# A change to a kernel

A Trainium2 kernel in raw Bass. Each change is traced through the code before it is run; then its result is given, and at the end why.

## The inputs

The reference program's inputs, by name, type and shape:

~~~text
x: float32 [3125, 96]
src: int32 [100000]
dst: int32 [100000]
edge_attr_16: float32 [100000, 16]
L0_gnn_bias1: float32 [96]
L0_gnn_bias2: float32 [96]
L0_gnn_gamma: float32 [96]
L0_gnn_beta: float32 [96]
L1_gnn_W_self1: float32 [96, 96]
L1_gnn_W_neigh1: float32 [96, 96]
L1_gnn_b1: float32 [96]
L1_gnn_W_self2: float32 [96, 96]
L1_gnn_W_neigh2: float32 [96, 96]
L1_gnn_b2: float32 [96]
L2_gnn_W1: float32 [96, 96]
L2_gnn_att_src1: float32 [96]
L2_gnn_att_dst1: float32 [96]
L2_gnn_b1: float32 [96]
L2_gnn_W2: float32 [96, 96]
L2_gnn_att_src2: float32 [96]
L2_gnn_att_dst2: float32 [96]
L2_gnn_b2: float32 [96]
L2_gnn_gn_weight: float32 [96]
L2_gnn_gn_bias: float32 [96]
L2_gnn_gn_mean_scale: float32 [96]
~~~

## The kernel

This version passes the check below. Parts that the changes do not touch are left out, as marked.

~~~python
from collections import namedtuple
from contextlib import ExitStack, contextmanager
import concourse.bass as bass
# ... lines 4 to 9 stand in the diff
P = 128
N = 3125
E = 100000
C = 96
NT = -(-N // P)
NP = NT * P
# ... lines 16 to 18 left out
EP, EF = 125, E // 125
EVEN = EP // 16 * 16
SRC_TILE = 0xF80
W = 17
NW = -(-N // W)
WT = 5
WE = WT * P
DIVIDE, SHIFT = 241, 12
SPAN = 3
KEYS = E + WE
CODES = NT * W
HALF = 0.5
PLACES = ((0, 0, 6), (1, 2, 10), (3, 9, 17), (2, 6, 15), (4, 13, 17))
BATCHES = [b for b, lo, hi in PLACES]
FROM = [lo * NT for b, lo, hi in PLACES]
WIDE = [(hi - lo) * NT for b, lo, hi in PLACES]
EVEN_WIDE = [n + n % 2 for n in WIDE]
# ... lines 36 to 50 stand in the diff
CENTRED = 3
class Chain:
    def __init__(self, eng, sem):
        self.eng, self.sem, self.n, self.reg, self.per = eng, sem, 0, None, 0
    def value(self):
        return self.n if self.reg is None else self.reg * self.per + self.n
    def __call__(self, ins):
        ins.then_inc(self.sem, 1)
        self.n += 1
        self.eng.wait_ge(self.sem, self.value())
    def lag(self, ins):
        ins.then_inc(self.sem, 1)
        self.n += 1
        self.eng.wait_ge(self.sem, self.value() - 1)
# ... lines 65 to 67 left out
    def all(self):
        self.eng.wait_ge(self.sem, self.value())
# ... lines 70 to 74 left out
def semaphores(nc, k, phase, names):
    held = namedtuple(phase, names)(*[nc.alloc_semaphore(f"{phase}_{n}") for n in names.split()])
# ... lines 77 to 85 left out
def pieces(array):
    return (array[0:EVEN * EF].rearrange("(p f) -> p f", p=EVEN),
            array[EVEN * EF:E].rearrange("(p f) -> p f", p=EP - EVEN))
def centre_rows(nc, k, dve, g, centred):
    return dve.tensor_tensor(tiles(k.H, g), tiles(k.X, g), across(group(k.mean0, g)), ALU.subtract).then_inc(centred, 1)
def value_rows(nc, k, dve, g, value):
# ... lines 92 to 113 stand in the diff
    rows_iota = sb("rows_iota", [P, P], F16)
    codes_iota = sb("codes_iota", [P, CODES + 2], F16)
    bound = sb("bound", [P, NW], F16)
    hot_row = sb("hot_row", [P, OCT * WT, P], F16)
    hot_rows = [hot_row, k.h_memory[:, :].bitcast(F16).rearrange("p (n q) -> p n q", q=P)]
    hot_early = sb("hot_early", [P, 2, OCT, EVEN_WIDE[EARLY_BATCH]], F16)
    hot_code = sb("hot_code", [P, 2, len(ALIKE) * QUAD, WIDE[ALIKE[0]]], F16)
    hot_middle = sb("hot_middle", [P, 2, OCT, EVEN_WIDE[MIDDLE]], F16)
    hot_last = sb("hot_last", [P, 2, QUAD, WIDE[BY_DISTANCE]], F16)
    negative = sb("negative", [P, 2, MOST], F32)
    distance = sb("distance", [P, 2, QUAD, WIDE[BY_DISTANCE]], F16)
    node_stats = sb("node_stats", [P, NT, 6], F32)
    part_sum = sb("part_sum", [P, NT], F32)
    zeros = sb("zeros", [P, P], F16)
    per_edge = sb("per_edge", [P, P], F16)
    base_i = sb("base_i", [P, 1], I32)
# ... lines 130 to 136 stand in the diff
    dst_scaled, row_f, code_f = (early(t, F32, EF) for t in range(4, 7))
    below = k.ADJ[0:EP, 7, 0:SPAN * NW].rearrange("p (r w) -> p r w", r=SPAN)
    later = k.ADJ[0:EP, 8, 0:SPAN * EF].rearrange("p (r f) -> p r f", r=SPAN)
    pads = k.ADJ[0:1, 9, 0:4 * WE].bitcast(F32).rearrange("p (e n) -> p e n", e=2)
# ... lines 141 to 147 stand in the diff
        sem("scaled_ready"), sem("rows_ready"), sem("rows_f_ready"), sem("codes_ready"))
    below_ready, count_ready, starts_ready = sem("below_ready"), sem("count_ready"), sem("starts_ready")
    window_in = [sem(f"window_in{n}") for n in range(len(LOADS))]
    keys_turned, keys_unpacked = sem("keys_turned"), sem("keys_unpacked")
    rows_hot, early_hot, codes_hot, middle_hot = sem("rows_hot"), sem("early_hot"), sem("codes_hot"), sem("middle_hot")
# ... lines 153 to 163 left out
    key_writes = 16 * 5
    octs = NW // OCT
    odd_last = max(o for o in range(octs) if o % 2)
    def unit_of(at, half):
        return UNITS.index((at, half))
    def quads(load):
        return range(FIRST[load] // QUAD, FIRST[load + 1] // QUAD)
# ... lines 171 to 175 left out
    g_code = window_keys[0:EP, :, :].rearrange("p a b -> p (a b)")[:, 0:EF]
    g_row_f = hot_row[0:EP, 2 * WT:, :].rearrange("p a b -> p (a b)")[:, 0:2 * EF].bitcast(F32)
    g_row = unpacked[0:EP, :, :, :, :].rearrange("p a b c e -> p (a b c e)")[:, 0:EF]
    g_hot_row = [hot_row[0:EP, b * WT:(b + 1) * WT, :] for b in range(2)]
    g_hot_code = [at.rearrange("p a n c -> p (a n c)")[0:EP, 0:WT * CODES].rearrange("p (j c) -> p j c", j=WT)
                  for at in (hot_code[:, :, :, :], hot_middle[:, :, :, :])]
    @block.sync
    def _(sp):
        for part, array in zip((dst[0:EVEN, :], dst[EVEN:EP, :]), pieces(d.dst)):
            sp.dma_start(part, array).then_inc(dst_in, 16)
        sp.wait_ge(pads_ready, 2)
        sp.dma_start(d.keys[:, E:KEYS], pads).then_inc(keys_out, 16)
        sp.wait_ge(x_pad, 1)
        for g in range(NG):
            full = min((g + 1) * G, NT - 1)
            sp.dma_start(k.X[:, g * G:full, :], d.x[g * G * P:full * P, :].rearrange("(t p) f -> p t f", p=P)).then_inc(x_in, 16)
        sp.dma_start(k.X[0:LAST, NT - 1, :], d.x[(NT - 1) * P:N, :]).then_inc(x_in, 16)
# ... lines 193 to 206 stand in the diff
        with sp.If(again):
            sp.dma_start(g_row_f, d.keys[0, 0:E].rearrange("(p f) -> p f", p=EP)).then_inc(g_keys_in, 16)
            sp.dma_start(g_code, d.keys[1, 0:E].rearrange("(p f) -> p f", p=EP)).then_inc(g_keys_in, 16)
            sp.wait_ge(g_keys_in, 32)
    @block.gpsimd
    def _(pool):
        chain = Chain(pool, pool_chain)
        pool.iota(bound[:, :], pattern=[[1, NW]], base=0, channel_multiplier=0,
                  allow_small_or_imprecise_dtypes=True).then_inc(iotas, 1)
        chain(pool.memset(k.ident[:, :], 0.0))
        pool.affine_select(out=k.ident[:, :], in_=k.ident[:, :], compare_op=ALU.not_equal, fill=1.0,
                           base=0, pattern=[[-1, P]], channel_multiplier=1).then_inc(idents, 1)
        pool.iota(own[:, :], pattern=[[CODES * OCT, MOST // OCT], [0, len(UNITS)], [CODES, QUAD]], base=0,
                  channel_multiplier=0, allow_small_or_imprecise_dtypes=True).then_inc(iotas, 1)
        pool.iota(rows_iota[:, :], pattern=[[1, P]], base=0, channel_multiplier=0,
                  allow_small_or_imprecise_dtypes=True).then_inc(iotas, 1)
        chain(pool.iota(codes_iota[:, :], pattern=[[1, CODES + 2]], base=0, channel_multiplier=0,
                        allow_small_or_imprecise_dtypes=True))
        pool.tensor_scalar(codes_iota[:, :], codes_iota[:, :], HALF, None, ALU.mult).then_inc(iotas, 1)
        pool.wait_ge(idents, 1)
        pool.tensor_copy(k.ident_h[:, :], k.ident[:, :]).then_inc(idents, 1)
        pool.tensor_scalar(k.loops_h[:, :], k.ident[:, :], UNIT, None, ALU.mult)
        pool.tensor_scalar(per_edge[:, :], k.ident[:, :], 1 / UNIT, None, ALU.mult)
        pool.memset(zeros[:, :], 0.0).then_inc(idents, 1)
        pool.wait_ge(iotas, 4)
        by_unit = own[:, :].rearrange("p (o u w) -> p o u w", u=len(UNITS), w=QUAD)
# ... lines 233 to 238 stand in the diff
        dve.memset(pads[:, 0, :], -1.0).then_inc(pads_ready, 1)
        dve.memset(pads[:, 1, :], HALF * NT * (N + P)).then_inc(pads_ready, 1)
        dve.memset(k.X[:, NT - 1, :], 0.0).then_inc(x_pad, 1)
# ... lines 242 to 247 stand in the diff
        for r in range(SPAN):
            chain.later(dve.tensor_scalar(bases[0:EP, r:r + 1], base_i[0:EP, :], float(r), None, ALU.add))
            chain.later(dve.tensor_scalar(edges[0:EP, r:r + 1], base_i[0:EP, :], float(r), HALF * NT * W, ALU.add, ALU.mult))
        dve.wait_ge(src_in, 32)
# ... lines 252 to 256 left out
        for r in range(1, SPAN):
            chain.later(dve.tensor_scalar(later[:, r, :], dst_scaled, edges[0:EP, r:r + 1], None, ALU.is_ge, ALU.add,
                                          accum_out=beyond[0:EP, r:r + 1]))
        chain.all()
        chain.later(dve.tensor_scalar(within[0:EP, 0:1], beyond[0:EP, 1:2], -1.0, float(EF), ALU.mult, ALU.add))
        chain.later(dve.tensor_copy(within[0:EP, 2:3], beyond[0:EP, 2:3]))
        chain(dve.tensor_tensor(within[0:EP, 1:2], beyond[0:EP, 1:2], beyond[0:EP, 2:3], ALU.subtract))
        dve.wait_ge(iotas, 1)
        for r in range(SPAN):
            dve.tensor_scalar(below[:, r, :], bound[0:EP, :], bases[0:EP, r:r + 1], within[0:EP, r:r + 1], ALU.is_gt,
# ... lines 267 to 275 stand in the diff
        dve.wait_ge(own_ready, len(UNITS))
        def unpack(load):
            n = LOADS[load] * WT
            keys = keys_ps[:, 0:2 * n].rearrange("p (n e) -> p n e", e=2)
            dve.wait_ge(keys_turned, load + 1)
            chain.later(dve.tensor_copy(unpacked[:, load % 2, 0, 0:n, :], keys[:, :, 0:1].to_broadcast([P, n, 2])))
            chain(nc.vector.scalar_tensor_tensor(out=unpacked[:, load % 2, 1, 0:n, :], in0=keys[:, :, 1:2].to_broadcast([P, n, 2]),
                                                 scalar=HALF * CODES * FIRST[load],
                                                 in1=own[:, 0:n].unsqueeze(2).to_broadcast([P, n, 2]),
                                                 op0=ALU.subtract, op1=ALU.subtract))
            last = unpacked[:, load % 2, 1, 0:n, 0].rearrange("p (o n) -> p o n", n=OCT * WT)[:, :, unit_of(BY_DISTANCE, 0) * QUAD:]
            dve.tensor_scalar(negative[:, load % 2, 0:LOADS[load]].rearrange("p (o w) -> p o w", w=OCT), last,
                              -1.0, None, ALU.mult).then_inc(keys_unpacked, 1)
        def equal(out, iota, keys, n, wide):
            return dve.tensor_tensor(out.rearrange("p n (a b) -> p n a b", b=2),
                                     iota[:, 0:wide].rearrange("p (a b) -> p a b", b=2).unsqueeze(1)
                                     .to_broadcast([P, n, wide // 2, 2]),
                                     keys.unsqueeze(2).to_broadcast([P, n, wide // 2, 2]), ALU.is_equal)
        def rows(load, o):
            at = (o - FIRST[load] // OCT) * OCT * WT
# ... lines 296 to 298 left out
        def codes(load, q):
            n = len(ALIKE) * QUAD
            at = (q // 2 - FIRST[load] // OCT) * OCT * WT + unit_of(ALIKE[0], q % 2) * QUAD
# ... lines 302 to 305 left out
        def both_quads(load, o, batch, into, done):
            at = (o - FIRST[load] // OCT) * OCT * WT + unit_of(batch, 0) * QUAD
            equal(into[:, o % 2, :, :], codes_iota, unpacked[:, load % 2, 1, at:at + OCT, :], OCT,
                  EVEN_WIDE[batch]).then_inc(done, 1)
        unpack(0)
        for load in range(len(LOADS)):
            for o in range(FIRST[load] // OCT, FIRST[load + 1] // OCT):
                rows(load, o)
# ... lines 314 to 316 left out
                if 2 * o == unpack_after(load) and load + 1 < len(LOADS):
                    unpack(load + 1)
                codes(load, 2 * o + 1)
                if 2 * o + 1 == unpack_after(load) and load + 1 < len(LOADS):
# ... lines 321 to 327 left out
        chain(nc.vector.scalar_tensor_tensor(out=part_sum[:, :], in0=part_sum[:, :], scalar=C / 4, in1=part_sum[:, :],
                                             op0=ALU.mult, op1=ALU.mult))
# ... lines 330 to 334 left out
        def degrees():
            return dve.tensor_reduce(k.out_deg[:, :], degree_ps[:, 0:CODES].rearrange("p (t w) -> p t w", w=W), axis=AX, op=ALU.add)
# ... lines 337 to 344 left out
        chain(dve.tensor_reduce(total[:, :], total_ps, axis=AX, op=ALU.add))
        dve.tensor_scalar(missed, total[:, :], float(E), None, ALU.is_lt).then_inc(flag_ready, 1)
# ... lines 347 to 351 left out
        again = dve.value_load(missed, min_val=0, max_val=1)
        with dve.If(again):
# ... lines 354 to 357 left out
            with dve.Fori(0, NW) as w:
# ... lines 359 to 362 left out
                with dve.Fori(0, batches // 2) as r:
                    for b in range(2):
                        dve.wait_ge(g_counted, w * batches + r * 2 + (b + 1))
                        dve.tensor_tensor(g_hot_row[b], rows_iota[0:EP, :].unsqueeze(1).to_broadcast([EP, WT, P]),
                                          g_row[:, bass.ds(r * 2 * WT + b * WT, WT)].unsqueeze(2).to_broadcast([EP, WT, P]),
                                          ALU.is_equal)
                        chain.all()
                        for j in range(WT):
                            last = dve.tensor_scalar(g_hot_code[b][:, j, :], codes_iota[0:EP, 0:CODES],
                                                     g_code[:, bass.ds(r * 2 * WT + (b * WT + j), 1)], None, ALU.is_equal)
                        last.then_inc(g_hot_ready, 1)
            chain.end(NW)
# ... lines 375 to 381 left out
            dve.wait_ge(g_centred, 1)
            value_rows(nc, k, dve, 0, valued)
            dve.wait_ge(valued, 2)
    @block.tensor
    def _(pe):
        def keep_busy(times):
            for _ in range(times):
# ... lines 389 to 403 stand in the diff
            for at, b in enumerate(BATCHES):
                first, second = unit_of(at, 0), unit_of(at, 1)
                last = nc.tensor.transpose(out[:, :, first:second + 1:second - first, :], window_keys[0:rows, load % 2, b * P:(b + 1) * P], k.ident[0:rows, 0:rows])
            last.then_inc(keys_turned, 1)
        def pair(q, half):
            p = 2 * q + half
            if p >= HELD:
                pe.wait_ge(stored, p - HELD + 1)
# ... lines 412 to 414 left out
            for at in range(WT):
# ... lines 416 to 421 left out
                for i in range(2):
# ... lines 423 to 425 left out
                    elif at in ALIKE:
                        code = hot_code[:, q % 2, ALIKE.index(at) * QUAD + w, :]
# ... lines 428 to 431 left out
                    last = nc.tensor.matmul(counts[:, 2 * (p % HELD) + i, FROM[at]:FROM[at] + WIDE[at]],
                                            hot_rows[o % 2][:, unit_of(at, q % 2) * QUAD + w, :], code,
                                            start=at == 0, stop=at == WT - 1, skip_group_check=True)
            last.then_inc(counted, 1)
        def degree(p):
            pe.wait_ge(stored, p + 1)
            for i in range(2):
                at = (2 * p + i) * W
                last = nc.tensor.matmul(degree_ps[:, 0:CODES], per_edge[:, :], k.ADJ[:, :, at:at + W],
                                        start=p == 0 and i == 0, stop=p == PAIRS - 1 and i == 1)
            return last
        turn(0)
        turn(1)
        for load in range(len(LOADS)):
            for q in quads(load):
                for half in range(2):
                    pair(q, half)
                    if 2 * q + half >= LATER:
                        degree(2 * q + half - LATER)
                if load and q == turn_after(load) and load + 1 < len(LOADS):
                    turn(load + 1)
        def stay_busy(times):
            for _ in range(times):
                nc.tensor.matmul(counts[:, 0, 0:P], k.ident_h[:, :], k.ident_h[:, :], start=True, stop=True)
# ... lines 456 to 460 left out
        nc.tensor.matmul(total_ps, k.ones[:, 0:1], k.out_deg[:, :], start=True, stop=True).then_inc(total_ready, 1)
        stay_busy(BUSY_TAIL)
        pe.wait_ge(flag_ready, 1)
        again = pe.value_load(missed, min_val=0, max_val=1)
        with pe.If(again):
            def clear(out, stop=False):
                return nc.tensor.matmul(out, zeros[:, :], codes_iota[:, 0:CODES], start=not stop, stop=stop)
            clear(degree_ps[:, 0:CODES])
            with pe.Fori(0, NW) as w:
                pe.wait_ge(g_stored, w + 1)
                clear(counts[:, 0, 0:CODES])
                with pe.Fori(0, batches // 2) as r:
                    for b in range(2):
                        pe.wait_ge(g_hot_ready, w * batches + r * 2 + (b + 1))
                        for j in range(WT):
                            last = nc.tensor.matmul(counts[:, 0, 0:CODES], g_hot_row[b][:, j, :], g_hot_code[b][:, j, :],
                                                    start=False, stop=False)
                        last.then_inc(g_counted, 1)
                clear(counts[:, 0, 0:CODES], stop=True).then_inc(g_window_done, 1)
                pe.wait_ge(g_stored, w + 2)
                nc.tensor.matmul(degree_ps[:, 0:CODES], per_edge[:, :], k.ADJ[:, :, bass.ds(w * W, W)], start=False,
                                 stop=False)
            clear(degree_ps[:, 0:CODES], stop=True).then_inc(g_degree_ready, 1)
    @block.scalar
    def _(act):
        for part, array in zip((src[0:EVEN, :], src[EVEN:EP, :]), pieces(d.src)):
            act.dma_start(part, array).then_inc(src_in, 16)
        act.preload_act_table(ACT.Copy)
        act.wait_ge(dst_in, 32)
        nc.scalar.activation(dst_scaled, dst, ACT.Copy, scale=HALF * NT).then_inc(scaled_ready, 1)
        act.wait_ge(rows_ready, 1)
        nc.scalar.activation(row_f, row_i, ACT.Copy).then_inc(rows_f_ready, 1)
# ... lines 493 to 507 stand in the diff
            act.wait_ge(keys_unpacked, load + 1)
            if q >= 2:
                act.wait_ge(last_hot, q - 1)
            for w in range(QUAD):
# ... lines 512 to 516 left out
            if q >= 2:
                act.wait_ge(counted, 2 * (q - 1))
            nc.scalar.activation(hot_last[:, q % 2, :, :], distance[:, q % 2, :, :], ACT.Relu, scale=-1 / HALF,
                                 bias=1.0).then_inc(last_hot, 1)
        of = [load for load in range(len(LOADS)) for q in quads(load)]
# ... lines 522 to 528 stand in the diff
            if p % 2 == 1 and p // 2 + 1 < len(of):
                one_hot(p // 2 + 1)
            act.wait_ge(counted, p + 1)
            nc.scalar.activation(k.ADJ[:, :, 2 * p * W:2 * (p + 1) * W].rearrange("p t (b o) -> p t b o", o=W),
                                 counts_of(2 * (p % HELD), 2), ACT.Copy, scale=UNIT).then_inc(stored, 1)
# ... lines 534 to 538 left out
        again = act.value_load(missed, min_val=0, max_val=1)
        with act.If(again):
            act.sem_inc(g_stored, 1)
            with act.Fori(0, NW) as w:
                act.wait_ge(g_window_done, w + 1)
                nc.scalar.activation(k.ADJ[:, :, bass.ds(w * W, W)].unsqueeze(2),
                                     counts_of(0, 1), ACT.Copy, scale=UNIT).then_inc(g_stored, 1)
            act.wait_ge(g_stored, NW + 1)
# ... lines 547 to 557 left out
def tiles(ap, g, n=G):
    return ap[:, g * n:(g + 1) * n, :] if isinstance(g, int) else ap[:, bass.ds(g * n, n), :]
def group(ap, g):
    return ap[:, g * G:(g + 1) * G]
def across(ap):
    return ap.unsqueeze(2).to_broadcast([P, ap.shape[1], C])
def down(ap, n=NT):
    return ap.unsqueeze(1).to_broadcast([P, n, C])
def part(y, q, g):
    return tiles(y, g)[:, :, q * C:(q + 1) * C]
def pe_aggregate(k, nc, pe, s, y, y_ready, reads, cols, after, drained=None, between=None, delayed=False):
    def product(j, i):
        return nc.tensor.matmul(k.ps[:, j % G, 0:cols], k.ADJ[:, i, j * P:(j + 1) * P], y[:, i, 0:cols],
                                start=i == 0, stop=i == NT - 1)
    for g in range(NG):
        pe.wait_ge(y_ready, g + 1)
        for j in range(G):
            if g == 0 and drained is not None:
# ... lines 576 to 580 left out
        if between is not None:
# ... lines 582 to 592 left out
def add_parts(nc, k, out, b):
    return nc.vector.tensor_reduce(out, k.ps[:, b, 0:ONE].rearrange("p (q f) -> p f q", q=PARTS), axis=AX, op=ALU.add)
def keep_busy(nc, k, bank, times):
    for _ in range(times):
        nc.tensor.matmul(k.ps[:, bank, 0:P], k.ident_h[:, :], k.ident_h[:, :], start=True, stop=True)
def act_high(nc, k, g, high, y):
    nc.scalar.activation(part(y, 0, g), tiles(k.H, g), ACT.Copy, scale=SCALE).then_inc(high, 1)
def dve_low(nc, k, dve, g, high, y_ready, y):
    dve.wait_ge(high, g + 1)
    nc.vector.scalar_tensor_tensor(out=part(y, 1, g), in0=tiles(k.H, g), scalar=SCALE, in1=part(y, 0, g), op0=ALU.mult,
# ... lines 603 to 629 left out
def load_rows(sp, loads, done):
    for to, of in loads:
        if len(of.shape) == 1:
            of = of.rearrange("(a f) -> a f", a=1).to_broadcast([P, C])
        sp.dma_start(to[:, :], of).then_inc(done, 16)
def turned_at(t, n=1):
    at = (NT - G + t) * P % (BANKS * 512)
    return at, at + n * P
def turned_spans(first, end):
    wraps = CHUNK * BANKS - (NT - G)
    cuts = [first, wraps, end] if first < wraps < end else [first, end]
    return [(t, *turned_at(t, z - t)) for t, z in zip(cuts, cuts[1:])]
def turn_tiles(nc, k, pe, tiles_turned, first, end):
    for t in range(first, end):
        a, z = turned_at(t)
        last = nc.tensor.transpose(flat(k.ps[0:C, :, :])[:, a:z], k.H[:, t, :], k.ident[:, :])
# ... lines 646 to 649 left out
    at = turned_at(n * CHUNK)[0]
# ... lines 651 to 655 left out
def convolutions(nc, k, d, c, block):
# ... lines 657 to 673 left out
    def _(sp):
        load_rows(sp, [(bias, d.bias1), (bias2, d.bias2)], s.vectors)
        for to, of in ((gamma, d.gamma), (beta, d.beta)):
            sp.dma_start(to, of.rearrange("(f a) -> f a", a=1)).then_inc(s.columns, 16)
# ... lines 678 to 685 left out
    def _(dve):
        chain = Chain(dve, s.chain)
# ... lines 688 to 695 left out
        chain(nc.vector.scalar_tensor_tensor(out=k.dis[:, :], in0=k.out_deg[:, :], scalar=1.0, in1=k.out_norm,
                                             op0=ALU.min, op1=ALU.mult))
# ... lines 698 to 709 left out
        spans = list(zip(range(len(FINISHED)), (0, *FINISHED), FINISHED))
# ... lines 711 to 771 left out
    def _(act):
# ... lines 773 to 776 left out
        for n, (first, end) in enumerate(zip((0, *FINISHED), FINISHED)):
# ... lines 778 to 804 left out
    def _(pe):
# ... lines 806 to 820 left out
        for n in range(2):
            nc.tensor.transpose(turned[:, n * C:(n + 1) * C], w_in[:, n, :], k.ident[0:C, 0:C]).then_inc(w.turned, 1)
# ... lines 823 to 826 left out
        for event, count, times in ((s.measured, NC + 1, 10), (s.var_h, 1, 8), (s.dev_h, 1, 10), (s.affine, 1, 16)):
            pe.wait_ge(event, count)
            keep_busy(nc, k, 4, times)
        for g in range(NG):
# ... lines 831 to 833 left out
            for t in range(G):
                last = nc.tensor.transpose(back(g)[:, t, :], gates[:, g % 3, t * P:(t + 1) * P], k.ident[0:C, 0:C])
# ... lines 836 to 839 left out
def sage(nc, k, d, c, block):
    names = "high summed emptied agg_ready turned copied product added "
    s = semaphores(nc, k, "sg1", names + "chain inputs parts_ready total_ready bound bound_root weights relu biased")
    u = semaphores(nc, k, "sg2", names + "y_ready stored x_stored adj_stored " + ROW_NAMES)
    ends = [0]
    def work(rows, cols):
        ends.append(ends[-1] + cols)
        return k.work[0:rows, ends[-2]:ends[-1]]
# ... lines 848 to 856 left out
    def _(sp):
# ... lines 858 to 863 left out
        for g in range(NG):
            sp.dma_start(d.kept_adj[g * G * P:(g + 1) * G * P, :].rearrange("(t p) q -> p t q", p=P), tiles(k.ADJ, g)).then_inc(u.adj_stored, 16)
# ... lines 866 to 873 left out
    def _(dve):
        chain = Chain(dve, s.chain)
        dve.wait_ge(s.inputs, 7 * 16)
        chain(dve.tensor_tensor(w_squares, w1[:, :], w1[:, :], ALU.mult))
        chain(dve.tensor_reduce(parts[:, 0:1], w_squares, axis=AX, op=ALU.add))
# ... lines 879 to 881 left out
        def weights():
            dve.wait_ge(s.total_ready, 1)
            dve.tensor_scalar(size[:, 0:1], k.ps[:, PRODUCT, 0:1], 2.0, 1e-30, ALU.mult, ALU.add).then_inc(s.bound, 1)
# ... lines 885 to 932 left out
    def _(act):
        act.wait_ge(s.bound, 1)
# ... lines 935 to 959 left out
    def _(pe):
        def turn(j, v):
# ... lines 962 to 964 left out
            nc.tensor.transpose(k.ps[0:C, TURNED, 0:P], A[:, j % 3, :], k.ident[:, :])
            nc.tensor.transpose(k.ps[0:C, TURNED, P:2 * P], k.H[:, j, :], k.ident[:, :]).then_inc(v.turned, 1)
# ... lines 967 to 973 left out
        def step(v, w):
            def after(j):
                if 1 <= j <= NT:
                    turn(j - 1, v)
                if j == 2 and v is s:
# ... lines 979 to 982 left out
        def bound(g):
# ... lines 984 to 988 left out
        pe_aggregate(k, nc, pe, s, k.Y2, k.y_ready, 1, ONE, first, k.drained, bound, True)
# ... lines 990 to 993 left out
def load_destinations(k, d, sp, ch, done):
    sp.dma_start(k.spare[:, ch % 2 * G * P:(ch % 2 + 1) * G * P].rearrange("p (t q) -> p t q", q=P),
                 d.a_dst[ch * G:(ch + 1) * G, :].unsqueeze(0).to_broadcast([P, G, P])).then_inc(done, 16)
def prepare_attention(nc, k, d, c, block, name, layer):
# ... lines 998 to 1010 left out
    def largest(dve, g):
        dve.wait_ge(s.emptied_a, g + 1)
        dve.tensor_reduce(size[:, g:g + 1], tiles(k.Hg, g)[:, :, 0:C], axis=mybir.AxisListType.XY, op=ALU.max,
# ... lines 1014 to 1019 left out
    def _(sp):
# ... lines 1021 to 1035 left out
    def _(dve):
        chain = Chain(dve, s.chain)
# ... lines 1038 to 1041 left out
        def scaled(g):
# ... lines 1043 to 1048 left out
            for a in range(2):
                if g:
                    dve.wait_ge(s.low_ready, 2 * (g - 1) + a + 1)
                dve.tensor_tensor(scratch[a], tiles(k.Hg, g)[:, :, 0:BC], group(factors[a], g).unsqueeze(2).to_broadcast([P, G, BC]),
                                  ALU.mult).then_inc(s.t_ready, 1)
        def low(g):
            for a in range(2):
                dve.wait_ge(s.high_ready, 2 * g + a + 1)
                into = tiles(features[a], g)
                nc.vector.scalar_tensor_tensor(out=into[:, :, BC:2 * BC], in0=scratch[a], scalar=FEATURE_SCALE, in1=into[:, :, 0:BC],
                                               op0=ALU.mult, op1=ALU.subtract).then_inc(s.low_ready, 1)
        chain(dve.memset(k.Hg[:, :, C:C + 1], 1.0))
        if first:
            dve.wait_ge(k.adj_stored, NG * 16)
            for from_tile, end, blocks in diagonal(k, 0, NT):
                dve.tensor_tensor(blocks, blocks, k.loops_h[:, :].unsqueeze(1).to_broadcast([P, end - from_tile, P]),
# ... lines 1065 to 1085 left out
        chain.later(dve.tensor_reduce(ext[:, 0:1], k.a_s[:, :], axis=AX, op=ALU.max))
        chain.later(dve.tensor_reduce(ext[:, 1:2], k.s3[:, :], axis=AX, op=ALU.max))
        largest(dve, NG - 1)
        dve.wait_ge(s.sized, NG)
        chain.later(dve.tensor_reduce(ext[:, 3:4], size[:, :], axis=AX, op=ALU.max))
        chain(dve.tensor_reduce(ext[:, 2:3], k.s2[:, :], axis=AX, op=ALU.max))
# ... lines 1092 to 1096 left out
        chain(dve.tensor_reduce(ext[0:4, 4:5], k.ps[0:4, 6, 0:P], axis=AX, op=ALU.max))
        dve.tensor_scalar(ext[0:4, 5:9], k.ident[0:4, 0:4], ext[0:4, 4:5], None, ALU.mult).then_inc(s.ex_diag, 1)
# ... lines 1099 to 1102 left out
        chain(dve.tensor_reduce(ext[0:1, 0:1], k.ps[0:1, 7, 0:4], axis=AX, op=ALU.max))
        chain(dve.tensor_scalar(k.wide[0:1, 0:1], ext[0:1, 0:1], ext[0:1, 9:10], SMALL, ALU.max, ALU.is_gt))
    @block.scalar
    def _(act):
# ... lines 1107 to 1153 left out
    def _(pe):
        def turn(g):
# ... lines 1156 to 1158 left out
            for t in range(G):
                last = nc.tensor.transpose(turned_banks(g)[:, t * P:(t + 1) * P], k.H[:, g * G + t, :], k.ident[:, :])
# ... lines 1161 to 1170 left out
        def busy_until(bank, *events):
            for event, count, times in events:
                pe.wait_ge(event, count)
# ... lines 1174 to 1186 left out
        nc.tensor.transpose(k.ps[0:NT, 2, 0:P], k.a_d[:, :], k.ident[:, :]).then_inc(s.ad_turned, 1)
        pe.wait_ge(s.extremes, 1)
        nc.tensor.transpose(k.ps[0:4, 6, 0:P], ext[:, 0:4], k.ident[:, :]).then_inc(s.ex_turned, 1)
# ... lines 1190 to 1219 left out
def diagonal(k, first, end):
    adj = flat(k.ADJ[:, :, :])
    full = min(end, NT - 1)
    most = adj[:, first * (NP + P):full * (NP + P)].rearrange("p (t q) -> p t q", q=NP + P)[:, :, 0:P]
    return [(first, full, most)] + ([(full, NT, adj[:, full * (NP + P):NT * NP].unsqueeze(1))] if end == NT else [])
def reload_chunk(k, d, sp, m):
    for n, a in enumerate([m] + [a for a in range(NG) if a != m]):
        sp.dma_start(k.ADJ[:, a * G:(a + 1) * G, m * G * P:(m + 1) * G * P],
# ... lines 1228 to 1230 left out
    for first, end, blocks in diagonal(k, m * G, (m + 1) * G):
# ... lines 1232 to 1234 left out
def turn_chunk(k, d, sp, m, first=0, end=NG):
    for a in range(first, end):
        sp.dma_start(k.ADJ[:, a * G:(a + 1) * G, m * G * P:(m + 1) * G * P],
                     d.kept_adj[a * G * P:(a + 1) * G * P, m * G * P:(m + 1) * G * P], transpose=True).then_inc(k.adj_turned[m], 16)
def attend(nc, k, d, name, b, last=False, passed=()):
    with ExitStack() as c:
# ... lines 1241 to 1253 left out
        def cols(ch, n):
            return bass.ds(ch * (STRIDE * P), n * P)
        def nodes(ch, n):
            return bass.ds(ch * STRIDE, n)
        def exact_vector(dve):
            chain = Chain(dve, s.chain)
            def maxima(ch, n):
                acc = (k.ps[:, ACC, 0:n * P], odd[:, 0:n * P])
                dve.wait_ge(s.larger, ch * NT + 1)
                for e in range(2):
                    dve.tensor_scalar(acc[e], k.ADJ[:, e, cols(ch, n)], k.a_unit[:, e:e + 1], None, ALU.min).then_inc(s.larger, 1)
                def step(i, e):
                    dve.wait_ge(s.larger, ch * NT + i)
                    nc.vector.scalar_tensor_tensor(out=acc[e], in0=k.ADJ[:, bass.ds(i, 1), cols(ch, n)].rearrange("p a q -> p (a q)"),
                                                   scalar=k.a_unit[:, bass.ds(i, 1)], in1=acc[e], op0=ALU.min,
# ... lines 1269 to 1275 left out
            def shifts(ch, n):
                dve.wait_ge(s.max_turned, ch + 1)
                ad, pk, uu, vv = k.a_d[:, nodes(ch, n)], peak[:, 0:n], u[:, 0:n], v[:, 0:n]
                chain(dve.tensor_reduce(pk, k.ps[:, TURN, 0:n * P].rearrange("p (b q) -> p b q", q=P), axis=AX, op=ALU.max))
# ... lines 1280 to 1289 left out
            def probability(ch, i, e, n):
                dve.wait_ge(s.small, ch * NT + (i + 1))
                dve.wait_ge(s.used, ch * NT + (i + 1))
                nc.vector.scalar_tensor_tensor(out=prob[:, e % 2, 0:n * P], in0=k.ps[:, EXPS[e % len(EXPS)], 0:n * P], scalar=BIG,
                                               in1=k.ADJ[:, bass.ds(i, 1), cols(ch, n)].rearrange("p a q -> p (a q)"),
# ... lines 1295 to 1302 left out
            def write(ch, n):
# ... lines 1304 to 1307 left out
                dve.tensor_tensor(out, sums[:, :, 0:C], rz[:, 0:n].unsqueeze(2).to_broadcast([P, n, C]), ALU.mult).then_inc(s.h_written, 1)
# ... lines 1309 to 1336 left out
        def exact_gpsimd(pool):
            for row_in in k.row_ready:
                pool.wait_ge(row_in, 16)
            def diagonals(ch, n):
                pool.wait_ge(s.uv_ready, ch + 1)
                for a, of in ((0, u), (1, v)):
                    pool.tensor_tensor(diag[:, a, 0:n * P].rearrange("p (b q) -> p b q", q=P),
                                       k.ident[:, :].unsqueeze(1).to_broadcast([P, n, P]),
                                       of[:, 0:n].unsqueeze(2).to_broadcast([P, n, P]), ALU.mult).then_inc(s.diag_ready, 1)
# ... lines 1346 to 1361 left out
        def exact_tensor(pe):
            def turn_maxima(ch, n):
                pe.wait_ge(s.max_ready, ch + 1)
                for b in range(n):
                    last = nc.tensor.transpose(k.ps[:, TURN, b * P:(b + 1) * P], odd[:, b * P:(b + 1) * P], k.ident[:, :])
                last.then_inc(s.max_turned, 1)
            def rows(ch, n):
# ... lines 1369 to 1452 left out
        def small_vector(dve):
            def over(u):
# ... lines 1455 to 1458 left out
                dve.tensor_tensor(masks(u, F16), masks(u, mybir.dt.bfloat16), counts_of(u), ALU.min).then_inc(t.over_ready, 1)
            def under(u):
                dve.wait_ge(t.over_ready, u + 1)
                dve.tensor_tensor(counts_of(u), counts_of(u), masks(u, F16), ALU.subtract).then_inc(t.under_ready, 1)
# ... lines 1463 to 1474 left out
            def write(ch):
                out = tiles(k.H, ch)
                dve.wait_ge(t.z_ready, ch + 1)
                dve.tensor_tensor(out, parts[:, :, 0:C], rz[:, 0:G].unsqueeze(2).to_broadcast([P, G, C]), ALU.mult).then_inc(t.h_written, 1)
# ... lines 1479 to 1572 left out
        def _(sp):
            for to, of in zip((k.mscale, k.gat_bias, k.norm_weight, k.norm_beta), (d.gn_mean_scale, b, d.gn_weight, d.gn_bias)):
                sp.dma_start(to, of.rearrange("(f a) -> f a", a=1)).then_inc(t.vectors, 16)
# ... lines 1576 to 1590 left out
        def _(dve):
# ... lines 1592 to 1598 left out
        def _(pool):
# ... lines 1600 to 1606 left out
        def _(act):
# ... lines 1608 to 1615 left out
        def _(pe):
# ... lines 1617 to 1621 left out
def graph_norm(nc, k, d, c, block, name):
# ... lines 1623 to 1626 left out
    def _(dve):
        chain = Chain(dve, s.chain)
# ... lines 1629 to 1632 left out
        chain.later(nc.vector.scalar_tensor_tensor(out=offset, in0=mean, scalar=unit, in1=less, op0=ALU.mult, op1=ALU.add))
# ... lines 1634 to 1642 left out
    def _(act):
# ... lines 1644 to 1648 left out
def last_norm(nc, k, d, c, block):
    s = semaphores(nc, k, "last", "scaled raised lifted bent added measured row_moments variance deviation row_scale row_factor row_shift "
                   "normal high y_ready unscaled summed emptied final stored")
# ... lines 1652 to 1662 left out
    def _(dve):
# ... lines 1664 to 1730 left out
    def _(act):
# ... lines 1732 to 1736 left out
        def rows(g):
# ... lines 1738 to 1742 left out
            nc.scalar.activation(part(k.Y, 0, g), tiles(R, g), ACT.Copy, scale=SCALE).then_inc(s.high, 1)
# ... lines 1744 to 1750 left out
    def _(pe):
# ... lines 1752 to 1777 left out
        for step, count, times in ((s.added, 1, 10), (s.measured, G, 14), (s.row_moments, G, 16), (s.row_shift, 1, 10)):
            pe.wait_ge(step, count)
# ... lines 1780 to 1798 left out
    def _(sp):
        turn_chunk(k, d, sp, NG - 2, HELD_BACK)
        turn_chunk(k, d, sp, NG - 1)
        for first, end in zip((0, *ENDS), ENDS):
# ... lines 1803 to 1809 left out
def network(nc, d):
    with ExitStack() as c:
        def sb(name, shape, dt):
            return c.enter_context(nc.sbuf_tensor(name, shape, dt))
        k = OnChip()
        k.held = []
        k.ADJ = sb("adjacency", [P, NT, NP], F16)
# ... lines 1817 to 1819 left out
        k.ident, k.ident_h, k.loops_h = sb("ident", [P, P], F32), sb("ident_h", [P, P], F16), sb("loops_h", [P, P], F16)
        k.ones, k.ones_h = sb("ones", [P, P], F32), sb("ones_h", [P, 2], F16)
# ... lines 1822 to 1855 left out
        with phases(nc) as (c, block):
# ... lines 1857 to 1860 left out
            def _(pool):
# ... lines 1862 to 1869 left out
        k.r_back, k.x_back = semaphores(nc, k, "back", "r x")
# ... lines 1871 to 1883 left out
def program(nc, shapes):
    arrays = {short: nc.dram_tensor(f"in_{name}", shapes[name][0], shapes[name][1], kind="ExternalInput").ap()
              for name, short in INPUTS.items()}
    arrays["keys"] = nc.dram_tensor("edge_keys", [2, KEYS], F32).ap()
    arrays["residual"] = nc.dram_tensor("residual", [P, NT, C], F32).ap()
    arrays["a_dst"] = nc.dram_tensor("a_dst_rows", [NT, P], F32).ap()
    arrays["kept_adj"] = nc.dram_tensor("kept_adj", [NP, NP], F16).ap()
    arrays["kept_diagonal"] = nc.dram_tensor("kept_diagonal", [P, NT, P], F16).ap()
    arrays["kept_x"] = nc.dram_tensor("kept_x", [P, NT, C], F32).ap()
    arrays["out"] = nc.dram_tensor("out_x", [N, C], F32, kind="ExternalOutput").ap()
# ... lines 1894 to 1904 left out
~~~

## The check

Each version is built for the chip and then run in the instruction-level simulator with its race detector on. The run must end, and the outputs must be finite and agree with the reference within bounds. A version can fail by a data race, a semaphore race, a deadlock, NaN or inf, wrong values, a read of memory that it has not written, or a refusal by the build. The simulator fills memory that was never written with NaN and refuses most reads of bytes that still belong to an earlier tile. The race detector takes semaphore waits and drains, with what follows from them, as order. Queue order serves between TensorE's matmuls and transposes, except in the row-tile case below; on another engine it does not order a compute instruction's write after an earlier compute instruction's read, whatever the distance. It also counts as data races, when nothing orders them, two engines on one PSUM bank and 32-partition quadrant, reads included; two matmuls from different row tiles of one tiling mode into one bank and quadrant; and two Pool instructions in which different Q7 cores both read or both write the same 16 partitions, the cores being counted from each operand's start partition. A wait on an engine's compute instruction covers its earlier compute instructions. Most reads of SBUF or PSUM bytes last written under another tensor's name are refused, padding included.

## Change 1, to the kernel above

~~~diff
--- before.py
+++ after.py
@@ -4,6 +4,7 @@
 from concourse import mybir
 F32, F16 = mybir.dt.float32, mybir.dt.float16
 I32 = mybir.dt.int32
+U32 = mybir.dt.uint32
 ALU = mybir.AluOpType
 ACT = mybir.ActivationFunctionType
 AX = mybir.AxisListType.X
@@ -36,15 +37,13 @@
 EARLY_BATCH, ALIKE, MIDDLE, BY_DISTANCE = 0, (1, 2), 3, 4
 QUAD, OCT = 4, 8
 UNITS = ((0, 0), (0, 1), (1, 0), (2, 0), (1, 1), (2, 1), (3, 0), (3, 1), (4, 0), (4, 1))
-ADDRESSES = 12
 LOADS = (8, 8, 16, 24, 32, 32, 32, 32)
 FIRST = [sum(LOADS[:n]) for n in range(len(LOADS) + 1)]
 MOST = max(LOADS)
 PAIRS = NW // 2
 HELD = 3
-BY_ACT = (4, 4, 3)
 LATER = 2
-STATS_FIRST = 2
+STATS_FIRST = (2, 8)
 BUSY_FIRST, BUSY_NEXT, BUSY_TAIL = 60, 45, 10
 UNIT = 0.25
 LN_EPS = 1e-5
@@ -92,22 +91,15 @@
     return nc.vector.scalar_tensor_tensor(out=tiles(k.H, g), in0=tiles(k.H, g), scalar=0.0,
                                           in1=across(group(k.roots[:, 1, :], g)),
                                           op0=ALU.max, op1=ALU.mult).then_inc(value, 1)
-def load_windows(nc, k, d, eng, engine, load, keys, windows, landed):
-    for at in range(0, len(windows), ADDRESSES):
-        some = windows[at:at + ADDRESSES]
-        _, starts = nc.values_load_multi_w_load_instructions(
-            k.start_i[0:1, some[0]:some[-1] + 1], engines=[engine], min_val=0, max_val=E,
-            skip_runtime_bounds_check_because="a start is a count of at most E edges")
-        for w, start in zip(some, starts):
-            i = w - FIRST[load]
-            eng.dma_start(keys[2 * i:2 * i + 2, load % 2, :], d.keys[:, bass.ds(start, WE)]).then_inc(landed, 16)
 def build_adjacency(nc, k, d, c):
     def sb(name, shape, dt):
         return c.enter_context(nc.sbuf_tensor(name, shape, dt))
     def sem(name):
         k.held.append(nc.alloc_semaphore(name))
         return k.held[-1]
-    k.start_i = sb("start_i", [1, NW], I32)
+    starts = sb("starts", [2 * MOST, len(LOADS)], U32)
+    second_keys = sb("second_keys", [P, 1], F32)
+    missed_i = sb("missed", [1, 1], I32)
     window_keys = sb("window_keys", [P, 2, WE], F32)
     unpacked = sb("unpacked", [P, 2, 2, MOST * WT, 2], F16)
     own = sb("own", [P, MOST * WT], F32)
@@ -130,7 +122,7 @@
     bases, edges = sb("bases", [P, SPAN], F32), sb("edges", [P, SPAN], F32)
     beyond, within = sb("beyond", [P, SPAN], F32), sb("within", [P, SPAN], F32)
     total = sb("total", [1, 1], F32)
-    missed = k.start_i[0:1, 0:1]
+    missed = missed_i[0:1, 0:1]
     def early(t, dt, n):
         return k.ADJ[0:EP, t, 0:2 * n].bitcast(dt)
     dst, src, row_i, tile_i = (early(t, I32, EF) for t in range(4))
@@ -141,7 +133,7 @@
     counts = c.enter_context(nc.psum_tensor("counts", [P, 2 * HELD, 512], F32))
     keys_ps = c.enter_context(nc.psum_tensor("keys_ps", [P, 512], F32))
     degree_ps = c.enter_context(nc.psum_tensor("degree_ps", [P, 512], F32))
-    count_ps, total_ps = degree_ps[0:1, 0:NW], keys_ps[0:1, 0:NT]
+    count_ps, total_ps = degree_ps[0:2 * MOST, 0:len(LOADS)], keys_ps[0:1, 0:NT]
     dst_in, src_in, x_in, keys_out = sem("dst_in"), sem("src_in"), sem("x_in"), sem("keys_out")
     pads_ready, x_pad, iotas, idents = sem("pads_ready"), sem("x_pad"), sem("iotas"), sem("idents")
     scaled_ready, rows_ready, rows_f_ready, codes_ready = (
@@ -193,14 +185,6 @@
         sp.wait_ge(codes_ready, 1)
         for part, array in zip((code_f[0:EVEN, :], code_f[EVEN:EP, :]), pieces(d.keys[1, 0:E])):
             sp.dma_start(array, part).then_inc(keys_out, 16)
-        sp.wait_ge(keys_out, key_writes)
-        sp.wait_ge(starts_ready, 1)
-        for load in range(len(LOADS)):
-            if load >= 2:
-                sp.wait_ge(keys_turned, load - 1)
-            windows = range(FIRST[load], FIRST[load + 1])
-            load_windows(nc, k, d, sp, mybir.EngineType.SP, load, window_keys,
-                         windows[:len(windows) - BY_ACT[load]] if load < len(BY_ACT) else windows, window_in[load])
         sp.wait_ge(x_in, 16 * (NG + 1))
         sp.wait_ge(flag_ready, 1)
         again = sp.value_load(missed, min_val=0, max_val=1)
@@ -233,6 +217,14 @@
         for u, (at, half) in enumerate(UNITS):
             pool.tensor_scalar(by_unit[:, :, u, :], by_unit[:, :, u, :], HALF, HALF * (CODES * QUAD * half + FROM[at]),
                                ALU.mult, ALU.add).then_inc(own_ready, 1)
+        pool.wait_ge(keys_out, key_writes)
+        for load in range(len(LOADS)):
+            if load >= 2:
+                pool.wait_ge(keys_turned, load - 1)
+            pool.wait_ge(starts_ready, 1 if load == 0 else 2)
+            rows = 2 * LOADS[load]
+            pool.indirect_dma_start(window_keys[0:rows, load % 2, :], None, d.keys.rearrange("e n -> (e n)").unsqueeze(0),
+                                    bass.IndirectOffsetOnAxis(ap=starts[0:rows, load:load + 1], axis=1)).then_inc(window_in[load], 16)
     @block.vector
     def _(dve):
         chain = Chain(dve, dve_chain)
@@ -242,6 +234,9 @@
         chain(dve.memset(k.ones_h[:, :], 1.0))
         chain(dve.memset(k.ones[:, :], 1.0))
         dve.memset(k.ADJ[:, :, NW * W:NP], 0.0)
+        dve.wait_ge(idents, 1)
+        chain(dve.tensor_reduce(second_keys[:, :], k.ident[:, :].rearrange("p (w e) -> p e w", e=2)[:, 1:2, :], axis=AX, op=ALU.add))
+        chain(dve.tensor_scalar(second_keys[:, :], second_keys[:, :], float(KEYS), None, ALU.mult))
         dve.wait_ge(dst_in, 32)
         chain(dve.tensor_scalar(base_i[0:EP, :], dst[:, 0:1], DIVIDE, None, ALU.mult))
         chain(dve.tensor_scalar(base_i[0:EP, :], base_i[0:EP, :], SHIFT, None, ALU.logical_shift_right))
@@ -267,9 +262,12 @@
                               ALU.mult).then_inc(below_ready, 1)
         dve.wait_ge(x_in, 16 * (NG + 1))
         for t in range(NT):
-            if t == STATS_FIRST:
-                dve.wait_ge(count_ready, 1)
-                dve.tensor_scalar(k.start_i[:, :], count_ps, 1.0, None, ALU.mult).then_inc(starts_ready, 1)
+            if t in STATS_FIRST:
+                part = STATS_FIRST.index(t)
+                dve.wait_ge(count_ready, part + 1)
+                some = slice(0, 1) if part == 0 else slice(1, len(LOADS))
+                dve.tensor_scalar(starts[:, some], count_ps[:, some], second_keys[0:2 * MOST, 0:1], None,
+                                  ALU.add).then_inc(starts_ready, 1)
             last = dve.bn_stats(node_stats[:, t, :], k.X[:, t, :])
         last.then_inc(stats_ready, 1)
         dve.wait_ge(iotas, 4)
@@ -389,15 +387,19 @@
                 nc.tensor.matmul(keys_ps[:, 0:NW], bound[:, 0:P], bound[:, :], start=True, stop=True)
         pe.wait_ge(iotas, 1)
         keep_busy(BUSY_FIRST)
-        for r in range(SPAN):
-            pe.wait_ge(below_ready, r + 1)
-            last = nc.tensor.matmul(count_ps, k.ones_h[0:EP, 0:1], below[:, r, :], start=r == 0, stop=r == SPAN - 1)
-        last.then_inc(count_ready, 1)
+        pe.wait_ge(below_ready, SPAN)
+        for load in range(len(LOADS)):
+            for r in range(SPAN):
+                of = below[:, r, FIRST[load]:FIRST[load] + MOST].unsqueeze(2).to_broadcast([EP, MOST, 2])
+                last = nc.tensor.matmul(count_ps[:, load:load + 1], of, k.ones_h[0:EP, 0:1], start=load == 0 and r == 0,
+                                        stop=r == SPAN - 1, skip_group_check=True)
+            if load in (0, len(LOADS) - 1):
+                last.then_inc(count_ready, 1)
         keep_busy(BUSY_NEXT)
         pe.wait_ge(idents, 3)
         def turn(load):
             rows = 2 * LOADS[load]
-            pe.wait_ge(window_in[load], 16 * LOADS[load])
+            pe.wait_ge(window_in[load], 16)
             if load > 0:
                 pe.wait_ge(keys_unpacked, load)
             out = keys_ps[:, 0:WT * rows].rearrange("p (o u e) -> p o u e", u=len(UNITS), e=2 * QUAD)
@@ -493,15 +495,6 @@
         act.wait_ge(rows_f_ready, 1)
         for part, array in zip((row_f[0:EVEN, :], row_f[EVEN:EP, :]), pieces(d.keys[0, 0:E])):
             act.dma_start(array, part).then_inc(keys_out, 16)
-        act.wait_ge(keys_out, key_writes)
-        act.wait_ge(starts_ready, 1)
-        def load_some(load):
-            if load >= 2:
-                act.wait_ge(keys_turned, load - 1)
-            load_windows(nc, k, d, act, mybir.EngineType.Activation, load, window_keys,
-                         range(FIRST[load + 1] - BY_ACT[load], FIRST[load + 1]), window_in[load])
-        load_some(0)
-        load_some(1)
         def counts_of(window, n):
             return counts[:, window:window + n, 0:CODES].rearrange("p b (o t) -> p t b o", t=NT)
         def distances(load, q):
@@ -522,7 +515,6 @@
         act.wait_ge(iotas, 4)
         distances(0, 0)
         one_hot(0)
-        load_some(2)
         for p in range(PAIRS):
             if p % 2 == 0 and p // 2 + 1 < len(of):
                 distances(of[p // 2 + 1], p // 2 + 1)
~~~

### Trace

1. The hunks in order.
 - Constants: `U32` added; `ADDRESSES` and `BY_ACT` go; `STATS_FIRST` becomes `(2, 8)`.
 - `load_windows` is removed.
 - New SBUF tensors are `starts` [64, 8] U32, `second_keys` [128, 1] F32 and `missed_i`, which now backs `missed`. `k.start_i` goes.
 - `count_ps` becomes `degree_ps[0:64, 0:8]`.
 - SP loses its window loads and its waits on `keys_out`, `starts_ready` and `keys_turned`.
 - Pool gains waits on `keys_out`, `keys_turned` and `starts_ready`, then one `indirect_dma_start` per load.
 - Vector builds `second_keys` from `k.ident`, then writes `starts` in two parts at t == 2 and t == 8.
 - Tensor makes 24 count matmuls with two `count_ready` increments, and `turn` waits for 16.
 - Scalar loses its loads and its waits.

2. Numbers. NT = 25, NW = 184, WE = 640, KEYS = 100640. FIRST = 0, 8, 16, 32, 56, 88, 120, 152, 184, and MOST = 32. The last slice of `below` is 152:184, inside 184, so no count matmul reads past the row.

3. `second_keys`. `dve.wait_ge(idents, 1)` follows the `affine_select`, the first `idents` increment, so the identity is complete. The view takes odd columns and sums 64 of them: odd partitions give 1, even give 0. Times 100640 this is the offset of the second key row. Input [128, 1, 64] reduces over X to [128, 1]. Both steps are under `chain`, so the in-place multiply is ordered and later readers see it. Pool reaches that increment without needing Vector's later work.

4. Count matmuls: operands. The stationary operand is `below[:, r, ...]` as [125, 32, 2] with each window doubled, so 64 columns on 125 rows. The moving operand is `ones_h[0:125, 0:1]`. The output is [64, 1] fp32 at column `load`. Rows 2i and 2i+1 both hold the start of window FIRST[load] + i. Entries are products up to 800, exact in F16, and the sums are fp32.

5. Count matmuls: written-bits. `start` is set only at load 0, r 0. By the Trainium skill's PSUM page that clears the whole 2 KiB bank over the written quadrants, here 0 and 1. Load 0 then sets column 0 and adds twice. Load 1 r 0 finds column 1 clear and overwrites, and r 1 and 2 add; load 7 does the same in column 7. Columns are disjoint, so the values are right.

6. `starts` values. `tensor_scalar(..., ALU.add)` reads fp32 PSUM and adds a [64, 1] fp32 scalar. The largest value is 100000 + 100640 = 200640, exact in fp32 and written as U32. The furthest gathered element ends at 200640 + 640 = 201280 = 2 × KEYS, just inside `d.keys`.

7. The Pool loads. `keys_out` reaches 80: pads 16, codes 32, rows 32. That matches `key_writes = 16 * 5`, and neither issuer depends on Pool's loads. Load 0 takes column 0 of `starts` rows 0:16 after `starts_ready` 1; load 1 takes column 1 after 2. Load 2 waits `keys_turned` 1, which frees slot 0; load 7 waits `keys_turned` 6, the turn of load 5 in slot 1. Each DMA adds 16 to its own semaphore, and `turn` waits 16. No cycle: Vector's `starts` writes need `x_in` and `count_ready`, neither from Pool's loads.

8. Waits removed from Scalar. Does its store into `k.ADJ` still follow the DMAs that read `row_f` and `code_f` there? Pool's wait on `keys_out` 80 precedes the indirect DMA; that raises `window_in`, Tensor turns, and `counted` is waited by Scalar before it stores. The transitive order holds. SP's retry branch stands behind `flag_ready`, later than all of this. `missed` is written under `missed_i` before any `value_load`.

9. The split read against the count matmuls. Is Tensor finished with the bank when Vector first reads it? Tensor runs:
 `for load in range(len(LOADS)):` with `if load in (0, len(LOADS) - 1): last.then_inc(count_ready, 1)`.
 After load 0, r 2 (the third matmul) `count_ready` is 1. Tensor waits on nothing and issues 21 more matmuls into `count_ps[:, 1:2]` up to `count_ps[:, 7:8]`, all in the `degree_ps` bank, partitions 0 to 63.

10. Vector runs at t == 2: `dve.wait_ge(count_ready, part + 1)`, that is 1, then reads `count_ps[:, 0:1]` on partitions 0 to 63 of that same bank. Only matmuls 1 to 3 are covered by this wait. The second wait, for 2, comes at t == 8, after the first read.

11. Could another edge order matmuls 4 to 24 before the read? Vector's earlier wait on `x_in` depends on SP's loads and `x_pad`, not on Tensor. The `below_ready` edge goes from Vector to Tensor, before all 24. Could an edge order the read before them? `starts_ready` is waited only by Pool, and Tensor meets its result in `turn(0)`, after the matmuls. No edge exists in either direction.

12. Different columns do not help. The Trainium skill's PSUM page says a Tensor write and a Vector read in one bank and quadrant collide even at disjoint columns, and the check counts this pair too. The two `bn_stats` in front of the read give only likely distance, not order. The former code made one increment after the last count matmul, so its read had no later count matmul beside it.

13. The bank's later use: `degree(0)` writes `degree_ps` only after `stored`. Vector's second `starts` write precedes `keys_unpacked` on its queue, and the hot codes and `counted` follow from that, so this pair is ordered.

14. Weighing. The values, offsets and waits of the indirect loads close. The unordered pair of step 9, 21 matmuls against the read of `count_ps[:, 0:1]`, is present on every schedule as missing order. The build form of the indirect DMA and of the doubled stationary operand shows no printed fault. The forecast is a data race reported on the `degree_ps` bank.

Verdict before the run: it fails with a data race (chance of passing: 10 in 100).

### Result

The version was refused by the build.

~~~text
AssertionError: matmul: the stationary operand (lhsT) lowers to [[80000, 125], [1, 32], [0, 2]], which must be a [K, M] pattern with exactly one free dimension (got 3 dims including the partition dim); slice or rearrange lhsT so its free dims merge (the compiler back end: "RHS AP can only have one free dimension")
  line 1887, in program: network(nc, d)
  line 1820, in network: build_adjacency(nc, k, d, c2)
  line 383, in build_adjacency: @block.tensor
  line 394, in _: last = nc.tensor.matmul(count_ps[:, load:load + 1], of, k.ones_h[0:EP, 0:1], start=load == 0 and r == 0,
~~~

## Trying a fix

The message is about the stationary operand of the count matmul. `of` doubles each window with `.unsqueeze(2).to_broadcast([EP, MOST, 2])`, which lowers to 125 partitions of step 80000, then [1, 32] and [0, 2]. Steps 1 and 0 cannot merge into the single free dimension required. Step 4 counted the columns and not the pattern. A repair must give 64 stationary columns at one step. `below` can hold every window twice: 3 * 2 * 184 = 1104 elements fit its row of `k.ADJ`, and Vector can read `bound` with the repeat. The refusal also hid the pair of steps 9 to 12, which still needs a cure: load 0 goes to a free bank of `counts`, so the early read stays early and shares no bank with the later 21 matmuls.

~~~diff
--- before.py
+++ after.py
@@ -128,5 +128,5 @@
     dst, src, row_i, tile_i = (early(t, I32, EF) for t in range(4))
     dst_scaled, row_f, code_f = (early(t, F32, EF) for t in range(4, 7))
-    below = k.ADJ[0:EP, 7, 0:SPAN * NW].rearrange("p (r w) -> p r w", r=SPAN)
+    below = k.ADJ[0:EP, 7, 0:SPAN * 2 * NW].rearrange("p (r w) -> p r w", r=SPAN)
     later = k.ADJ[0:EP, 8, 0:SPAN * EF].rearrange("p (r f) -> p r f", r=SPAN)
     pads = k.ADJ[0:1, 9, 0:4 * WE].bitcast(F32).rearrange("p (e n) -> p e n", e=2)
@@ -135,4 +135,5 @@
     degree_ps = c.enter_context(nc.psum_tensor("degree_ps", [P, 512], F32))
     count_ps, total_ps = degree_ps[0:2 * MOST, 0:len(LOADS)], keys_ps[0:1, 0:NT]
+    first_ps = counts[0:2 * MOST, 0, 0:1]
     dst_in, src_in, x_in, keys_out = sem("dst_in"), sem("src_in"), sem("x_in"), sem("keys_out")
     pads_ready, x_pad, iotas, idents = sem("pads_ready"), sem("x_pad"), sem("iotas"), sem("idents")
@@ -259,5 +260,7 @@
         dve.wait_ge(iotas, 1)
         for r in range(SPAN):
-            dve.tensor_scalar(below[:, r, :], bound[0:EP, :], bases[0:EP, r:r + 1], within[0:EP, r:r + 1], ALU.is_gt,
+            dve.tensor_scalar(below[:, r, :].rearrange("p (w e) -> p w e", e=2),
+                              bound[0:EP, :].unsqueeze(2).to_broadcast([EP, NW, 2]),
+                              bases[0:EP, r:r + 1], within[0:EP, r:r + 1], ALU.is_gt,
                               ALU.mult).then_inc(below_ready, 1)
         dve.wait_ge(x_in, 16 * (NG + 1))
@@ -267,5 +270,5 @@
                 dve.wait_ge(count_ready, part + 1)
                 some = slice(0, 1) if part == 0 else slice(1, len(LOADS))
-                dve.tensor_scalar(starts[:, some], count_ps[:, some], second_keys[0:2 * MOST, 0:1], None,
+                dve.tensor_scalar(starts[:, some], first_ps if part == 0 else count_ps[:, some], second_keys[0:2 * MOST, 0:1], None,
                                   ALU.add).then_inc(starts_ready, 1)
             last = dve.bn_stats(node_stats[:, t, :], k.X[:, t, :])
@@ -391,6 +394,7 @@
         for load in range(len(LOADS)):
             for r in range(SPAN):
-                of = below[:, r, FIRST[load]:FIRST[load] + MOST].unsqueeze(2).to_broadcast([EP, MOST, 2])
-                last = nc.tensor.matmul(count_ps[:, load:load + 1], of, k.ones_h[0:EP, 0:1], start=load == 0 and r == 0,
+                of = below[:, r, 2 * FIRST[load]:2 * (FIRST[load] + MOST)]
+                into = first_ps if load == 0 else count_ps[:, load:load + 1]
+                last = nc.tensor.matmul(into, of, k.ones_h[0:EP, 0:1], start=load < 2 and r == 0,
                                         stop=r == SPAN - 1, skip_group_check=True)
             if load in (0, len(LOADS) - 1):
~~~

The stationary slice becomes 64 adjacent elements, ending at most at 2 * 184 = 368. Load 0 starts its own bank and load 1 starts the `degree_ps` bank. Tensor next writes bank 0 of `counts` after `turn(0)`, which follows `window_in`, Pool and `starts_ready` 1, so the first read is over. The row of `below` ends at 1104, short of the cleared columns from 3128. The chief risk left is the form and offset handling of the untested `indirect_dma_start`. Chance of passing: 70 in 100.

The patched version passed the check.

The run confirms that the patched program builds and passes the check; it was not run on a chip. The patch cures the fault for the check and adds no wait. It keeps the split read and the indirect loads, and costs the repeated windows in `below` and one column of a `counts` bank. No run tested the repaired stationary operand without the bank split, so the race of steps 9 to 12 was never shown by a report.

## Why change 1 failed

The rule that decides the case comes from the message: the stationary operand must be a [K, M] pattern with exactly one free dimension. A broadcast dimension of step 0 and count 2 inside a dimension of step 1 is a second one, since the two steps do not merge. Before the change `k.ones_h[0:EP, 0:1]` was stationary and `below[:, r, :]` was moving, each with one free dimension.

The second fault, found in the trace and not run, has its rule in the Trainium skill's PSUM page: two engines must be kept apart by bank and quadrant, not by column.

On a chip. The build refuses this version, so no program exists and nothing reaches a chip.

The trace in hindsight. Step 4 wrote the stationary operand down as [125, 32, 2] and went on to "64 columns on 125 rows", as if the two free dimensions counted as one M dimension. It did not write out their steps, and the diff shows that the two operands swap roles. Step 14 then said that the doubled operand "shows no printed fault" without a test.

Steps 9 to 12 named a second fault. The count of 21 and the missing edge hold in the printed code, but the build stopped first, so the race was not run. The patched version does not have the pair: load 0 writes `first_ps` in bank 0 of `counts`, and the 21 later matmuls write the `degree_ps` bank. Step 14 ranked this race first, although a build refusal precedes any race report.

To carry over. When a change moves a broadcast or multi-dimensional view into a matmul's stationary operand, write out its step and count pairs and check that the free dimensions merge into one, before looking for races.
